# A change to a kernel

A Trainium2 kernel in raw Bass for eight cores. Each change is traced through the code before it is run; then its result is given, and at the end why.

## The inputs

From the reference program:

~~~python
kernel_name = 'mk_seq_preln_d2_jaxref_r8_445b5a'
~~~

The reference program's inputs, by name, type and shape, before any split over the cores:

~~~text
L0_attn_x: float32 [2, 2048, 128]
L0_attn_w_qkv: float32 [128, 384]
L0_attn_w_proj: float32 [128, 128]
L0_attn_b_proj: float32 [128]
L0_ffn_w_gate: float32 [352, 128]
L0_ffn_w_up: float32 [352, 128]
L0_ffn_w_down: float32 [128, 352]
L1_attn_la_wqs: float32 [16, 128, 64]
L1_attn_la_wks: float32 [16, 128, 64]
L1_attn_la_wvs: float32 [16, 128, 64]
L1_attn_la_pw: float32 [1024, 128]
L1_attn_la_pb: float32 [128]
L1_attn_la_g: float32 [128]
L1_attn_la_b: float32 [128]
L1_attn_lf_w1: float32 [128, 512]
L1_attn_lf_b1: float32 [512]
L1_attn_lf_w2: float32 [512, 128]
L1_attn_lf_b2: float32 [128]
L1_attn_lf_g: float32 [128]
L1_attn_lf_b: float32 [128]
L1_attn_sa_wqs: float32 [16, 128, 64]
L1_attn_sa_wks: float32 [16, 128, 64]
L1_attn_sa_wvs: float32 [16, 128, 64]
L1_attn_sa_pw: float32 [1024, 128]
L1_attn_sa_pb: float32 [128]
L1_attn_sa_g: float32 [128]
L1_attn_sa_b: float32 [128]
L1_attn_pf_w1: float32 [128, 512]
L1_attn_pf_b1: float32 [512]
L1_attn_pf_w2: float32 [512, 128]
L1_attn_pf_b2: float32 [128]
L1_attn_pf_g: float32 [128]
L1_attn_pf_b: float32 [128]
L1_ffn_Wqkv: float32 [6, 128, 3072]
L1_ffn_q_scale: float32 [6, 64]
L1_ffn_k_scale: float32 [6, 64]
L1_ffn_Wo: float32 [6, 1024, 128]
L1_ffn_ln_g: float32 [6, 128]
L1_ffn_ln_b: float32 [6, 128]
L1_ffn_W1: float32 [6, 128, 682]
L1_ffn_b1: float32 [6, 682]
L1_ffn_W2: float32 [6, 341, 128]
L1_ffn_b2: float32 [6, 128]
~~~

## The kernel

This version passes the check below. Parts that the changes do not touch are left out, as marked.

~~~python
from contextlib import ExitStack
import concourse.bass as bass
from concourse import mybir
from concourse.alu_op_type import AluOpType as ALU
import numpy as np
F32 = mybir.dt.float32
BF16 = mybir.dt.bfloat16
ACT = mybir.ActivationFunctionType
AX = mybir.AxisListType
P = 128
D = 128
BATCH, SEQ = 2, 2048
NCORES = 8
CPB = NCORES // BATCH
NT = SEQ // P
NTB = NT
CH = 4
NC = NT // CH
CW = CH * P
EPS = 1e-5
W32 = 32
NWIN = SEQ // W32
NTD = 6
# ... lines 24 to 28 left out
H0, HD0 = 16, 8
NPART = 3
PAIRS = ((0, 0), (0, 1), (1, 0), (1, 1), (0, 2), (2, 0))
HALF = 64
MROW = 32
HPG = 4
NG0 = H0 // HPG
QC = 512
H, HD = 16, 64
# ... lines 38 to 56 left out
class Kit:
# ... lines 58 to 61 left out
    def sb(self, name, shape, dt=F32):
        return self.ctx.enter_context(self.nc.sbuf_tensor(self.tag + name, shape, dt))
    def ps(self, name, shape, dt=F32):
        return self.ctx.enter_context(self.nc.psum_tensor(self.tag + name, shape, dt))
    def sem(self, name):
        self.sems.append(self.nc.alloc_semaphore(name=self.tag + name))
        return self.sems[-1]
# ... lines 69 to 77 left out
    for to, src in moves:
# ... lines 79 to 83 left out
        stored, loaded = k.sem("stored"), k.sem("loaded")
# ... lines 85 to 94 left out
        eps = k.sb("eps", [P, 1])
# ... lines 96 to 130 left out
def window_pass(nc, R, w, const, prefetch):
    W = W32
# ... lines 133 to 144 left out
        pS = k.ps("pS", [P, 2, 512])
# ... lines 146 to 163 left out
                nc.tensor.transpose(x_bank, R[:, t, :], const["ident"][:, :]).then_inc(x_T, 1)
# ... lines 165 to 173 left out
            def scores(t, r):
                if r == 0:
                    pe.wait_ge(t_sb, upto(t, 4))
                    pe.wait_ge(shifted, upto(t - 1))
                    pe.wait_ge(x_s, upto(min(t + 2, NT - 1)))
                    pe.wait_ge(y_sb, upto(t - 2))
                for i in range(HP):
                    for q in range(WPT):
                        lo = W * q
                        last = nc.tensor.matmul(pS[lo:lo + W, r, i * W:(i + 1) * W], qT[64 * r:64 * r + 64, i, lo:lo + W],
                                                kT[64 * r:64 * r + 64, i, lo:lo + W], start=True, stop=True,
                                                skip_group_check=True)
                if r == 1:
                    last.then_inc(scored, 1)
# ... lines 188 to 303 left out
def moments(nc, dve, st, mv, src, n=CH):
# ... lines 305 to 308 left out
        last = nc.vector.bn_aggr(mv[:, i, :], st[:, i, :])
    return last
def normalise(nc, dve, out, src, mv, sd, rs, n=CH):
# ... lines 312 to 314 left out
        last = nc.vector.tensor_scalar(out[:, i, :], src[:, i, :], mv[:, i, 0:1], rs[:, i:i + 1],
                                       ALU.subtract, ALU.mult)
    return last
def relu_pass(nc, tag, R, w, const, prefetch=(), n_chunks=NC, ch=CH, plain=None):
    AHEAD = min(3, n_chunks)
    NJ = F1 // P
    with ExitStack() as ctx:
# ... lines 322 to 334 left out
        py = k.ps("py", [P, CW])
# ... lines 336 to 357 left out
        def _(pe):
            def step(c, p):
                one = has(c - 1, n_chunks)
# ... lines 361 to 370 left out
                        last = nc.tensor.transpose(pa[:, i * P:(i + 1) * P], x1[:, c % (AHEAD + 1), i, :], const["ident"][:, :])
# ... lines 372 to 382 left out
        def _(act):
# ... lines 384 to 389 left out
            def step(c, p):
# ... lines 391 to 453 left out
def split_qkv_pass(nc, R, x, Vc, scratch, stacks, w, const, moves, fp4):
    with ExitStack() as ctx:
# ... lines 456 to 460 left out
        rest = k.sb("rest", [P, 2, CW])
        parts = k.sb("parts", [P, 2, 2, NPART, CW], BF16)
# ... lines 463 to 468 left out
        qk_ps, high, middle, split = k.sem("qk_ps"), k.sem("high"), k.sem("middle"), k.sem("split")
# ... lines 470 to 476 left out
        def first_stacks(half, r):
            cols = slice(half * SEQ // 2, (half + 1) * SEQ // 2)
            q = of_parity(scratch["q"][:, 0:HPG * HD0, cols], r)
            k2 = scratch["k"][0:HPG, :, cols].rearrange("(jj r) (a d) t -> r a d jj t", r=2, d=HD0)[r]
            lo, late = HALF * r, HALF * r + MROW + NPART
            places = [("q", q, (0, 0, 1, 1), (0, 2)), ("k", k2, (0, 1, 0, 1), (2, 0))]
            moves = []
            for name, parts_of, low, high in places:
                rows = [lo + HD0 * i for i in range(4)] + [late, late + HD0]
# ... lines 486 to 491 left out
        def _(pe):
# ... lines 493 to 496 left out
                    last = nc.tensor.transpose(pa[:, i * P:(i + 1) * P], xn[:, i, :], const["ident"][:, :])
# ... lines 498 to 501 left out
            for c in range(NC):
                pe.wait_ge(n_T, upto(c))
                pe.wait_ge(split, upto(c - 2))
# ... lines 505 to 516 left out
        def _(act):
            def first(c):
                act.wait_ge(momented, upto(c))
                nc.scalar.activation(sd[:, :], mv[:, :, 1], ACT.Sqrt, bias=const["eps"][:, 0:1]).then_inc(rooted, 1)
                act.wait_ge(n_ps, upto(c))
                act.wait_ge(v_ps, upto(c - 2))
                nc.scalar.copy(xnT[:, c % 2, :], pa[:, :]).then_inc(n_T, 1)
# ... lines 524 to 526 left out
            for c in range(NC):
                act.wait_ge(qk_ps, upto(c))
                act.wait_ge(written[c % 2], upto(c // 2 - 1, NW))
                nc.scalar.copy(parts[:, c % 2, :, 0, :], pqk[:, c % 2, :, :]).then_inc(high, 1)
# ... lines 531 to 538 left out
                if c == NC // 2:
                    for earlier in range(c):
                        parts_landed(act, earlier)
                    for to, src in first_stacks(0, 1):
                        act.dma_start(to, src).then_inc(odd_stacked, 16)
            for c in range(NC // 2, NC):
                parts_landed(act, c)
            for to, src in first_stacks(1, 1):
                act.dma_start(to, src).then_inc(odd_stacked, 16)
            act.wait_ge(fp4_in, 16 * len(fp4.moves))
# ... lines 549 to 551 left out
        def _(dve):
            nc.vector.memset(const["eps"][:, :], EPS).then_inc(eps_set, 1)
            nc.vector.memset(Vc[:, :, :, :, :], 1.0).then_inc(ones, 1)
            def norm(c):
                src = R[:, c * CH:(c + 1) * CH, :]
                dve.wait_ge(x_in[c], 16)
                moments(nc, dve, st, mv, src).then_inc(momented, 1)
                dve.wait_ge(rooted, upto(c))
                dve.wait_ge(n_ps, upto(c - 1))
                normalise(nc, dve, xn, src, mv, sd, rs).then_inc(n_sb, 1)
                dve.drain()
            norm(0)
            for c in range(NC):
# ... lines 565 to 567 left out
                dve.wait_ge(high, upto(c))
# ... lines 569 to 572 left out
                nc.vector.tensor_tensor(out=parts[:, p, :, 2, :], in0=rest[:, :, :], in1=parts[:, p, :, 1, :],
                                        op=ALU.subtract).then_inc(split, 1)
                dve.drain()
        @block.gpsimd
        def _(pool):
# ... lines 578 to 581 left out
            nc.gpsimd.memset(stacks["none"][:, :].bitcast(F32), 0.0)
            for lo in (MROW, HALF + MROW):
                pool.drain()
                nc.gpsimd.memset(stacks["q"][lo:lo + NPART].bitcast(F32), 0.0)
                pool.drain()
                nc.gpsimd.memset(stacks["k"][lo:lo + NPART].bitcast(F32), two_ones)
        @block.sync
        def _(sp):
            def load(c):
                tiles = slice(c * CH, (c + 1) * CH)
                sp.dma_start(R[:, tiles, :], x[c * CW:(c + 1) * CW, :].rearrange("(t p) f -> p t f", p=P)).then_inc(x_in[c], 16)
            load(0)
            sp.dma_start(const["ident"][:, :], const["ident_d"]).then_inc(ident_in, 16)
# ... lines 595 to 601 stand in the diff
            for to, src in fp4.moves:
                sp.dma_start(to, src).then_inc(fp4_in, 16)
            for c in range(NC):
                sp.wait_ge(split, upto(c))
                cols = slice(c * CW, (c + 1) * CW)
                sp.dma_start(scratch["q"][:, :, cols].rearrange("a p t -> p a t"),
                             parts[:, c % 2, 0, :, :]).then_inc(written[c % 2], 16)
                for a in range(NPART):
                    sp.dma_start(scratch["k"][:, a * HD0:(a + 1) * HD0, cols],
                                 parts[:, c % 2, 1, a, :]).then_inc(written[c % 2], 16)
                if c == NC // 2:
                    for earlier in range(c):
                        parts_landed(sp, earlier)
                    for to, src in first_stacks(0, 0):
                        sp.dma_start(to, src).then_inc(even_stacked, 16)
            for c in range(NC // 2, NC):
                parts_landed(sp, c)
            for to, src in first_stacks(1, 0):
                sp.dma_start(to, src).then_inc(even_stacked, 16)
            sp.wait_ge(rest_in, 16 * len(others))
            sp.wait_ge(even_stacked, 16 * 2 * len(first_stacks(0, 0)))
            sp.wait_ge(odd_stacked, 16 * 2 * len(first_stacks(0, 1)))
def full_attention_pass(nc, Vc, AO, scratch, stacks, const, fp4):
    qst, kst, vst = stacks["q"], stacks["k"], stacks["v"]
# ... lines 626 to 639 stand in the diff
        pS = k.ps("pS", [P, 4, 512])
# ... lines 641 to 781 stand in the diff
                bank_free(use)
                for qt in range(NQT):
# ... lines 784 to 873 stand in the diff
                dve.drain()
                o = bank(use).rearrange("p (a d) -> p a d", d=32)
                nc.vector.reciprocal(rs[:, :].unsqueeze(2), o[:, :, HD0:HD0 + 1])
                dve.drain()
                nc.vector.tensor_tensor(out=AO[:, n, :, :], in0=o[:, :, 0:HD0],
                                        in1=bcast(rs[:, :], HD0), op=ALU.mult).then_inc(o_out, 1)
            def round_weights():
                fp4_levels(nc, dve, fp4.ws[:, :, :], fp4.ax[:, :, :], fp4.n, fp4.buf, halved, lambda: None)
                dve.wait_ge(signed, 1)
                nc.vector.tensor_tensor(out=fp4.ws[:, :, :], in0=fp4.buf["lev"][:, :, :], in1=fp4.sg[:, :, :], op=ALU.mult)
# ... lines 884 to 889 stand in the diff
                    output(use)
def head_output_pass(nc, AO, R, w, const):
    NQ, NQT = SEQ // QC, QC // P
    with ExitStack() as ctx:
        k = Kit(nc, ctx, "ho_")
        at = k.sb("at", [P, 2, CH, D])
        aT = k.sb("aT", [P, 2, CW])
        pa, py = k.ps("pa", [P, 2, CW]), k.ps("py", [P, 2, CW])
# ... lines 898 to 905 left out
                    last = nc.tensor.transpose(pa[:, c % 2, i * P:(i + 1) * P], at[:, c % 2, i, :], const["ident"][:, :])
# ... lines 907 to 918 left out
        def _(act):
            def gather(c):
                act.wait_ge(a_ps, upto(c - 2))
                for g in range(NG0):
                    src = AO[:, g * NQ + c, :, :].rearrange("p (t j) d -> p t (j d)", j=HPG)
# ... lines 924 to 926 left out
            for c in range(NC):
# ... lines 928 to 931 left out
                nc.scalar.copy(aT[:, c % 2, :], pa[:, c % 2, :]).then_inc(a_T, 1)
        @block.vector
        def _(dve):
# ... lines 935 to 937 left out
            for c in range(NC):
                r4 = R[:, c * CH:(c + 1) * CH, :]
                dve.wait_ge(y_ps, upto(c))
                nc.vector.tensor_tensor(out=r4, in0=r4, in1=py[:, c % 2, :].rearrange("p (a n) -> p a n", n=D),
                                        op=ALU.add).then_inc(y_in, 1)
# ... lines 943 to 954 left out
        self.moves = [(self.ws[0:m, o + j * nbx:o + (j + 1) * nbx, :].rearrange("p a b -> p (a b)"), src[j * P:j * P + m, :])
                      for o, src in ((0, a["L0_ffn_w_gate"]), (3 * nbx, a["L0_ffn_w_up"]))
                      for j, m in enumerate(F_CHUNKS)]
# ... lines 958 to 961 left out
    nc.vector.tensor_reduce(bm, x, AX.X, ALU.max, apply_absolute_value=True)
# ... lines 963 to 982 left out
def fp4_pass(nc, R, fp4, const, prefetch=()):
    NBX, NBH = D // FB, F0 // FB
    FCH, ws = F_CHUNKS, fp4.ws
    with ExitStack() as ctx:
# ... lines 987 to 1007 left out
        py = k.ps("py", [P, CW])
# ... lines 1009 to 1033 left out
        def _(pe):
            def turn(c, i):
                pe.wait_ge(t_sb, upto(c, CH, i - 2 - CH + 1))
                for j, m in enumerate(FCH):
                    last = nc.tensor.transpose(pt[0:m, i % 2, j * P:(j + 1) * P], hq[:, i, j * P:j * P + m],
                                               const["ident"][:, :])
                last.then_inc(t_ps, 1)
# ... lines 1041 to 1048 left out
            def gates(c, tiles):
                pe.wait_ge(x_T, upto(c))
                for i in tiles:
                    first = c * CH + i < 2
# ... lines 1053 to 1067 left out
            for n, (m, of) in enumerate(weight_parts):
                if n >= 2:
                    pe.wait_ge(w_sb, n - 1)
                rows = of.shape[0]
                nc.tensor.transpose(pt[0:m, n % 2, 0:rows], of, const["ident"][0:rows, 0:rows]).then_inc(w_ps, 1)
# ... lines 1073 to 1087 left out
                        last = nc.tensor.transpose(pa[:, i * P:(i + 1) * P], xq[:, i, :], const["ident"][:, :])
                    last.then_inc(x_ps, 1)
        @block.scalar
        def _(act):
# ... lines 1092 to 1109 left out
            for c in range(NC + 2):
                now, one = has(c, NC), has(c - 1, NC)
# ... lines 1112 to 1146 left out
        def _(pool):
            def step(c, p):
# ... lines 1149 to 1157 left out
        def _(dve):
# ... lines 1159 to 1169 left out
            def step(c, p):
                if c >= 2 and has(c - 1, NC):
                    gated(c - 1, (0, 1))
                if has(c, NC):
                    src = R[:, c * CH:(c + 1) * CH, :]
# ... lines 1175 to 1206 left out
def row(a, n=P):
    return a.unsqueeze(0).broadcast_to([P, n])
def global_attention_stage(nc, X, fp4, a, scratch, const):
    with ExitStack() as ctx:
        k = Kit(nc, ctx, "A_")
        w = {"qkv": k.sb("qkv", [P, 3 * D]), "proj": k.sb("proj", [P, D]), "bias": k.sb("bias", [P, D])}
        AO = k.sb("AO", [P, NT, H0, HD0])
        Vc = k.sb("Vc", [P, NG0, NTB, HPG, HD0 + 1])
        moves = {"qkv": a["L0_attn_w_qkv"],
                 "others": [(w["proj"][:, :], a["L0_attn_w_proj"]), (w["bias"][:, :], row(a["L0_attn_b_proj"]))]}
        stacks = {"q": k.sb("qst", [P, 2, HPG // 2, SEQ], BF16), "k": k.sb("kst", [P, 2, HPG // 2, SEQ], BF16),
                  "v": k.sb("vst", [P, 2, NTB, HPG, 32]), "none": k.sb("none", [NPART, SEQ], BF16)}
# ... lines 1219 to 1247 left out
def across_pass(nc, E, Q, w, const, prefetch):
    NS, G = NT // 2, 4
    W = NWIN
# ... lines 1251 to 1263 left out
        pS = k.ps("pS", [P, 2, 512])
# ... lines 1265 to 1284 left out
                    last = nc.tensor.transpose(pt[:, X_BANK, i * P:(i + 1) * P], src, const["ident"][:, :])
# ... lines 1286 to 1300 left out
            def scores(s, r):
                if r == 0:
                    pe.wait_ge(t_sb, upto(s, NF))
                    pe.wait_ge(shifted, upto(s - 1))
                for i in range(HP):
                    for g in range(G):
                        last = nc.tensor.matmul(
                            pS[W32 * g:W32 * g + W32, r, i * W:(i + 1) * W], qT[64 * r:64 * r + 64, i, W32 * g:W32 * g + W32],
                            kT[64 * r:64 * r + 64, g // 2, i, W * (g % 2):W * (g % 2) + W], start=True, stop=True,
                            skip_group_check=True)
                if r == 1:
                    last.then_inc(scored, 1)
# ... lines 1313 to 1445 left out
        window_pass(nc, E, weights.w, const, prefetch=weights.feed("la", "lf") + prefetch)
# ... lines 1447 to 1449 left out
        across_pass(nc, E, Q, weights.w, const, prefetch=weights.feed("sa", "pf"))
# ... lines 1451 to 1473 left out
        moves = [(self.w1[:, :], a["L1_ffn_W1"][l]),
                 (self.w2[:, 0:2, :], w2[0:2 * P, :].rearrange("(c p) n -> p c n", p=P)),
                 (self.w2[0:JW2[2], 2, :], w2[2 * P:F2, :]),
                 (self.w2[ONE_ROW:ONE_ROW + 1, 2, :], a["L1_ffn_b2"][l:l + 1]),
                 (self.g[:, :], a["L1_ffn_ln_g"][l].unsqueeze(1)), (self.b[:, :], a["L1_ffn_ln_b"][l].unsqueeze(1))]
# ... lines 1479 to 1490 left out
def rotary_stage(nc, R, sets, tab, const):
# ... lines 1492 to 1497 left out
    W, SCALE = 2 * W32, 8.0
    with ExitStack() as ctx:
# ... lines 1500 to 1525 left out
        pS = k.ps("pS", [P, 2, 512])
# ... lines 1527 to 1534 left out
        s_ps, momented, ln_inverted, n_sb = k.sem("s_ps"), k.sem("momented"), k.sem("ln_inverted"), k.sem("n_sb")
# ... lines 1536 to 1540 left out
        turn = [("normed", 4), ("c0", 1), ("c1", 1), ("c2", 1), ("out", 3), ("c3", 1), ("down", 4), ("shift", 3), ("x", -1)]
        place = {use: i for i, (use, _) in enumerate(turn)}
# ... lines 1543 to 1545 left out
        def bank(use, t):
            return pt[:, slot(use, t) % 2, :]
# ... lines 1548 to 1589 left out
        def _(pe):
# ... lines 1591 to 1613 left out
            def scores(t, r):
                if r == 0:
                    pe.wait_ge(t_sb, upto(t, 4))
                    pe.wait_ge(k_next, upto(t - 1))
                    pe.wait_ge(shifted, upto(t - 1))
                    if has(t - 3, n_items):
                        pe.wait_ge(h_sb, upto(t - 3, NJ2))
                    for half in range(2):
                        rows = slice(64 * half, 64 * half + 64)
                        nc.tensor.matmul(pS[:, half, :], tab["spread"][rows, :],
                                         tab["mask"][rows, tile[t]:tile[t] + 1, :].broadcast_to([64, HP, W]),
                                         start=True, stop=False, skip_group_check=True)
                for i in range(HP):
                    for q in range(WPT):
                        lo = W32 * q
                        last = nc.tensor.matmul(
                            pS[lo:lo + W32, r, i * W:(i + 1) * W], qT[64 * r:64 * r + 64, i, lo:lo + W32],
                            kT[64 * r:64 * r + 64, t % 2, i, lo:lo + W], start=False, stop=True, skip_group_check=True)
                if r == 1:
                    last.then_inc(scored, 1)
# ... lines 1634 to 1667 left out
                nc.tensor.matmul(o[:, 0:64], const["ident"][:, :], mid[:, t % 4, 0:64], start=True, stop=True)
# ... lines 1669 to 1695 left out
            for t in range(n_items + 4):
                now, one, two, three, four = (has(t - i, n_items) for i in range(5))
# ... lines 1698 to 1736 left out
        def _(act):
# ... lines 1738 to 1742 left out
            def features(t, c):
# ... lines 1744 to 1746 left out
                src = bank(f"c{c}", t).rearrange("p (a n) -> p a n", n=P)
# ... lines 1748 to 1773 left out
            def exps(t):
                act.wait_ge(shifted, upto(t))
                act.wait_ge(scaled, upto(t - 1))
                nc.scalar.activation(pr[:, :], z[:, :], ACT.Exp, scale=SCALE).then_inc(exped, 1)
            def output(t):
# ... lines 1779 to 1782 left out
            def next_keys(t):
                act.wait_ge(t_sb, upto(t, 4))
                nc.scalar.activation(kT[:, (t + 1) % 2, :, 0:W32], kT[:, t % 2, :, P:P + W32], ACT.Copy,
                                     scale=tab["kfac"][:, 0:1]).then_inc(k_next, 1)
# ... lines 1787 to 1802 left out
            for t in range(n_items + 4):
                now, one, two, three, four = (has(t - i, n_items) for i in range(5))
# ... lines 1805 to 1841 left out
        def _(dve):
# ... lines 1843 to 1854 left out
            def rotate(t, c):
# ... lines 1856 to 1861 left out
                src = pj[:, c % 2, :].rearrange("p (h d) -> p h d", d=HD)
# ... lines 1863 to 1911 left out
            def fed(t):
                dve.wait_ge(f_ps, upto(t))
                nc.vector.tensor_tensor(out=R[:, tile[t], :], in0=mid[:, t % 4, :],
                                        in1=bank("down", t)[:, 0:D], op=ALU.add).then_inc(f_sb, 1)
            def row_moments(t):
                dve.wait_ge(s_ps, upto(t))
# ... lines 1918 to 1920 left out
            for t in range(-1, n_items + 4):
                now, one, two, three, four = (has(t - i, n_items) for i in range(5))
# ... lines 1923 to 1953 left out
        def _(pool):
# ... lines 1955 to 1991 left out
            for t in range(n_items + 2):
# ... lines 1993 to 2008 left out
                pool.wait_ge(added, upto(t, 4))
                pool.wait_ge(t_ps, upto(t - 1, 4))
                for c in range(4):
                    nc.gpsimd.tensor_tensor(
                        out=qn[:, c, :].rearrange("p (h d) -> p h d", d=HD),
                        in0=qc[:, c, :].rearrange("p (h d) -> p h d", d=HD),
# ... lines 2015 to 2028 stand in the diff
        tables = rotary_tables(rk)
        rotary = [RotaryWeights(nc, Kit(nc, ctx, f"D_{i}_"), a) for i in range(2)]
        Y = k.sb("Y", [P, NT, D])
        with ExitStack() as stage:
            window = WindowWeights(Kit(nc, stage, "C_"), a)
            fp4_pass(nc, X, fp4, const,
                     prefetch=window.attention("la", W32))
            add_norm_pass(nc, "n1_", X, Y, NT, False)
            window_stage(nc, Y, window, order, const,
                         table_moves(tables, a) + rotary[0].projections(0) + rotary[0].output(0) + rotary[0].feed(0))
        add_norm_pass(nc, "n2_", X, Y, NTD, True)
        rotary_stage(nc, Y, rotary, tables, const)
        add_pass(nc, X, Y)
# ... lines 2042 to 2044 left out
def host_tables(s):
# ... lines 2046 to 2048 left out
    half = np.arange(0, HD, 2, dtype=f32)
    inv_freq = (f32(1.0) / f32(10000.0) ** (half / f32(HD))).astype(f32)
    place = (first_window(s) * W32 + np.arange(NTD * P)) % SEQ
    freqs = place.astype(f32)[:, None] * inv_freq[None, :]
    base = (half.astype(np.float64) + 0.4 * HD) / (1.4 * HD)
    scale = base[None, :] ** ((p[:, None] - P // 2) / 16.0)
# ... lines 2055 to 2063 left out
    mask[:] = np.where((i < j) | (i > j + W32), -1e30, 0.0)[:, None, :]
    inner = np.ones((P, NTD))
    for t in np.flatnonzero(place[::P] == 0):
        mask[:W32, t, :W32] = -1e30
        mask[64:64 + W32, t, :W32] = -1e30
        inner[:, t] = 0.0
    shift = np.zeros((P, 3, P))
    shift[p[:-1], 0, p[1:]] = 1.0
    shift[P - 1, 1, 0] = 1.0
    shift[P - 1, 2, 0] = inner[0, 1]
    first = np.arange(P) < W32
    spread = np.where(((p % 64) < W32)[:, None], first[None, :], ~first[None, :]) * (p[:, None] % W32 == np.arange(P)[None, :] % W32)
    own = (p[:, None] % W32 == np.arange(NWIN)[None, :])
# ... lines 2077 to 2083 stand in the diff
        "c_kfac": np.tile(base ** (P / 16.0), 4).astype(f32)[:, None],
        "c_inner": inner.astype(f32),
        "c_shift": shift.astype(f32),
        "c_own64": own.astype(f32),
        "c_own32": own32.astype(f32),
    }
def kernel(**inputs):
# ... lines 2091 to 2093 left out
    weights = {n: np.ascontiguousarray(v) for n, v in inputs.items() if n != "L0_attn_x"}
    x = np.ascontiguousarray(inputs["L0_attn_x"])
# ... lines 2096 to 2106 left out
    for core in range(NCORES):
# ... lines 2108 to 2110 left out
        rows = min((NTD - 1) * P, SEQ - start)
        y[b, start + skip:start + rows] = result.results[core]["out"][skip:rows]
    return y
~~~

## The check

Each version is built for the chip and then run in the instruction-level simulator with its race detector on. The run must end, and the outputs must be finite and agree with the reference within bounds. A version can fail by a data race, a semaphore race, a deadlock, NaN or inf, wrong values, a read of memory that it has not written, or a refusal by the build. The simulator fills memory that was never written with NaN and refuses most reads of bytes that still belong to an earlier tile. The race detector takes semaphore waits and drains, with what follows from them, as order. Queue order serves between TensorE's matmuls and transposes, except in the row-tile case below; on another engine it does not order a compute instruction's write after an earlier compute instruction's read, whatever the distance. It also counts as data races, when nothing orders them, two engines on one PSUM bank and 32-partition quadrant, reads included; two matmuls from different row tiles of one tiling mode into one bank and quadrant; and two Pool instructions in which different Q7 cores both read or both write the same 16 partitions, the cores being counted from each operand's start partition. A wait on an engine's compute instruction covers its earlier compute instructions. Most reads of SBUF or PSUM bytes last written under another tensor's name are refused, padding included.

## Change 1, to the kernel above

~~~diff
--- before.py
+++ after.py
@@ -595,7 +595,7 @@
             sp.dma_start(w["qkv"][:, :], moves["qkv"]).then_inc(qkv_in, 16)
             for c in range(1, NC):
                 load(c)
-            others = [(const["identb"][:, :], const["identb_d"])] + moves["others"]
+            others = moves["others"]
             for to, src in others:
                 sp.dma_start(to, src).then_inc(rest_in, 16)
             sp.wait_ge(fp4_zeroed, 1)
@@ -626,14 +626,23 @@
     KT, NQ, NQT, NKB = NTB, SEQ // QC, QC // P, SEQ // 512
     NGRP = NG0
     STEPS = NGRP * NQ
-    NU = HPG * NQT * NKB
+    NROW = STEPS * NQT
+    PER_ROW = HPG * NKB - 2
+    FOLDED = 128
     K = len(PAIRS) * HD0 + NPART
+    ORDER = ("S00 S01 M1 S10 S11 M0 V0 M0 E1 M1 E0 V1 M1",
+             "S00 M0 S01 M1 S10 S11 V0 M1 V1",
+             "S00 S01 M0 M1 S10 S11 V0 M0 V1",
+             "S00 S01 M0 M1 S10 S11 V0 M0 V1")
     with ExitStack() as ctx:
         k = Kit(nc, ctx, "fa_")
         pe_ = k.sb("pexp", [P, 2, HPG, QC])
+        pair_out, excess = k.sb("pair", [P, 2, 512]), k.sb("excess", [P, 2, 256])
+        pair_max = k.sb("pair_max", [P, 2, 2, FOLDED])
         mxb = k.sb("mxb", [P, NQT, HPG, NKB])
         mx, mr = k.sb("mx", [P, NQT, HPG]), k.sb("mr", [P, NQT, HPG])
-        mpart = k.sb("mpart", [P, NQT, HPG, NPART], BF16)
+        mpart = k.sb("mpart", [P, NQT, 32], BF16)
+        mT = k.sb("mT", [P, NQT, 32], BF16)
         oS = k.sb("oS", [P, QC])
         rs = k.sb("rs", [P, NQT * HPG])
         pM = k.ps("pM", [P, 3, 512])
@@ -641,141 +650,196 @@
         pO = k.ps("pO", [P, 512])
         stacked = [[k.sem(f"stacked{p}_{j}") for j in range(HPG)] for p in range(2)]
         v_in, max_ps, max_sb, max_done = k.sem("v_in"), k.sem("max_ps"), k.sem("max_sb"), k.sem("max_done")
-        m_split, m_ps, m_row = k.sem("m_split"), k.sem("m_ps"), k.sem("m_row")
-        s_ps, e_sb, pv_done = k.sem("s_ps"), k.sem("e_sb"), k.sem("pv_done")
+        padded, m_split, turned, m_out = k.sem("padded"), k.sem("m_split"), k.sem("turned"), k.sem("m_out")
+        m_row = [k.sem(f"m_row{i}") for i in range(2 * NQT)]
+        pair_ps, pair_done, folded, pv_done = k.sem("pair_ps"), k.sem("pair_done"), k.sem("folded"), k.sem("pv_done")
         halved, signed = k.sem("halved"), k.sem("signed")
         o_sb, o_tp, o_out = k.sem("o_sb"), k.sem("o_tp"), k.sem("o_out")
         block = ctx.enter_context(nc.Block())
-        units = [(n, qt, 2 * jj + r, kb) for n in range(STEPS) for qt in range(NQT) for jj in range(HPG // 2)
-                 for kb in range(NKB) for r in (1, 0)]
-        LAST_OF_QT = (HPG - 2, NKB - 1)
-        LEAD, OUT_KT, ROW_LAG = 12, 1, 2
-        PER_HALF = 2
-        stream, opening, beside, closing = [], {}, {}, {}
-        def put(slot, use):
-            slot.append(len(stream))
-            stream.append(use)
-        first, rows_due = [], {}
-        for i, u in enumerate(units[0:NU + LEAD]):
-            put(first, ("unit",) + u)
-            qt, of_qt = divmod(i, NU // NQT)
-            if of_qt == LEAD // 2 and qt:
-                put(first, ("row", 0, qt - 1))
-        done = NU + LEAD
+        LEAD, PAIR_LEAD, PAIR_AT, TURN_LAG, OUT_KT = 20, 6, 4, 4, 1
+        order = [o.split() for o in ORDER]
+        halves = [int(tok[1]) for o in order for tok in o if tok[0] == "M"]
+        assert len(halves) == PER_ROW and halves.count(0) == PER_ROW // 2
+        def of_row(s):
+            left = {r: [(2 * jj + r, kb) for jj in range(HPG // 2) for kb in range(NKB) if (jj, kb) != (0, 0)]
+                    for r in range(2)}
+            return [(s,) + left[halves[(i - LEAD) % PER_ROW]].pop(0) for i in range(PER_ROW)]
+        units = [u for s in range(NROW) for u in of_row(s)]
+        ordinal = {u: i for i, u in enumerate(units)}
+        program = []
+        done = 0
+        def put_unit():
+            nonlocal done
+            if done < len(units):
+                program.append(("unit",) + units[done])
+                done += 1
+        def put_pair(s):
+            if s < NROW:
+                program.append(("pair", s))
+        put_pair(0)
+        while done < NQT * PER_ROW + LEAD:
+            if done % PER_ROW == PAIR_AT and done // PER_ROW + 1 < PAIR_LEAD:
+                put_pair(done // PER_ROW + 1)
+            put_unit()
         for n in range(STEPS):
             for kt in range(KT):
-                for use in rows_due.pop((n, kt), []):
-                    put(opening.setdefault((n, kt), []), use)
-                for hp in range(2):
-                    slot = beside.setdefault((n, kt, hp), [])
-                    for u in units[done:done + PER_HALF]:
-                        put(slot, ("unit",) + u)
-                        if u[2:] == LAST_OF_QT:
-                            rows_due.setdefault((n, kt + ROW_LAG), []).append(("row", u[0], u[1]))
-                    done += PER_HALF
+                for tok in order[kt % 4]:
+                    if tok[0] == "S":
+                        program.append(("score", n, kt, int(tok[1]), int(tok[2])))
+                    elif tok[0] == "V" and (n or kt):
+                        program.append(("times_v",) + ((n, kt - 1) if kt else (n - 1, KT - 1)) + (int(tok[1]),))
+                    elif tok == "E1":
+                        put_pair(n * NQT + kt // 4 + PAIR_LEAD)
+                    elif tok[0] == "M":
+                        put_unit()
                 if kt == OUT_KT and n:
-                    put(closing.setdefault((n, kt), []), ("output", n - 1))
-        last = []
-        put(last, ("output", STEPS - 1))
-        assert done >= len(units) and not rows_due
+                    program.append(("output", n - 1))
+        program += [("times_v", STEPS - 1, KT - 1, hp) for hp in range(2)] + [("output", STEPS - 1)]
+        assert done == len(units)
+        stream = [use for use in program if use[0] in ("unit", "output")]
         index = {use: i for i, use in enumerate(stream)}
-        ordinal = {u: i for i, u in enumerate(units)}
-        def pair(hp):
-            return slice(2 * hp, 2 * hp + 2)
+        pairs = [use for use in program if use[0] == "pair" or (use[0] == "score" and use[4] == 1)]
+        place = {("exp",) + use[1:4] if use[0] == "score" else use: i for i, use in enumerate(pairs)}
         def bank(use):
             return pM[:, index[use] % 3, :]
+        def pair_banks(i):
+            return slice(2 * (i % 2), 2 * (i % 2) + 2)
         def stack(j):
             lo = HALF * (j % 2)
             return slice(lo, lo + K)
         def max_rows(j):
             lo = HALF * (j % 2) + MROW
             return slice(lo, lo + NPART)
-        def load(eng, gi, heads):
-            par = gi % 2
-            for j in heads:
+        def stack_moves(gi):
+            par, moves = gi % 2, []
+            for j in range(HPG):
                 h, lo, jj = gi * HPG + j, HALF * (j % 2), j // 2
                 late = lo + MROW + NPART
                 q = scratch["q"][:, h * HD0:(h + 1) * HD0, :]
                 k2 = scratch["k"][h].rearrange("(a d) t -> a d t", d=HD0)
                 k = scratch["k"][h:h + 1]
-                moves = [(qst[lo:lo + 16, par, jj, :], q[0:1].broadcast_to([2, HD0, SEQ])),
-                         (qst[lo + 16:lo + 32, par, jj, :], q[1:2].broadcast_to([2, HD0, SEQ])),
-                         (qst[late:late + HD0, par, jj, :], q[0]),
-                         (qst[late + HD0:late + 2 * HD0, par, jj, :], q[2]),
-                         (kst[lo:lo + 32, par, jj, :], k[:, 0:2 * HD0, :].broadcast_to([2, 2 * HD0, SEQ])),
-                         (kst[late:late + HD0, par, jj, :], k2[2]),
-                         (kst[late + HD0:late + 2 * HD0, par, jj, :], k2[0])]
+                of_head = [(qst[lo:lo + 16, par, jj, :], q[0:1].broadcast_to([2, HD0, SEQ])),
+                           (qst[lo + 16:lo + 32, par, jj, :], q[1:2].broadcast_to([2, HD0, SEQ])),
+                           (qst[late:late + HD0, par, jj, :], q[0]),
+                           (qst[late + HD0:late + 2 * HD0, par, jj, :], q[2]),
+                           (kst[lo:lo + 32, par, jj, :], k[:, 0:2 * HD0, :].broadcast_to([2, 2 * HD0, SEQ])),
+                           (kst[late:late + HD0, par, jj, :], k2[2]),
+                           (kst[late + HD0:late + 2 * HD0, par, jj, :], k2[0])]
                 if gi >= 2:
-                    moves.append((qst[max_rows(j), par, jj, :], stacks["none"][0:NPART, :]))
-                assert len(moves) == N_MOVES + (gi >= 2)
-                for to, src in moves:
-                    eng.dma_start(to, src).then_inc(stacked[par][j], 16)
+                    of_head.append((qst[max_rows(j), par, jj, :], stacks["none"][0:NPART, :]))
+                assert len(of_head) == N_MOVES + (gi >= 2)
+                moves += [(j, to, src) for to, src in of_head]
+            return moves
         N_MOVES = 7
         def loaded(gi):
             return 16 * {1: N_MOVES, 2: N_MOVES + 1, 3: 2 * N_MOVES + 1}[gi]
         @block.sync
         def _(sp):
-            load(sp, 1, range(HPG))
-            for gi in range(2, NGRP):
-                sp.wait_ge(o_out, (gi - 1) * NQ)
-                load(sp, gi, range(HPG))
+            def load(gi, moves):
+                for j, to, src in moves:
+                    sp.dma_start(to, src).then_inc(stacked[gi % 2][j], 16)
+            def rows(s):
+                n, qt = divmod(s, NQT)
+                sp.wait_ge(turned, s + 1)
+                sp.dma_start(scratch["rows"][s], mT[:, qt, :]).then_inc(m_out, 16)
+                sp.wait_ge(m_out, 16 * (s + 1))
+                parts = scratch["rows"][s].rearrange("(g c) q -> c g q", g=4)
+                q0 = n % NQ * QC + qt * P
+                for r in range(2):
+                    for jj in range(HPG // 2):
+                        c = (2 * jj + r) * NPART
+                        sp.dma_start(qst[max_rows(r), n // NQ % 2, jj, q0:q0 + P].rearrange("c (g q) -> c g q", g=4),
+                                     parts[c:c + NPART]).then_inc(m_row[s % (2 * NQT)], 16)
+            load(1, stack_moves(1))
+            FIRST_ROW, OVER = NQT + 2, 8
+            for s in range(NROW):
+                rows(s)
+                gi, piece = divmod(s - FIRST_ROW, NQ * NQT)
+                gi += 2
+                if 2 <= gi < NGRP and piece < OVER:
+                    if piece == 0:
+                        sp.wait_ge(o_out, (gi - 1) * NQ)
+                    moves = stack_moves(gi)
+                    size = len(moves) // OVER
+                    load(gi, moves[piece * size:(piece + 1) * size])
         @block.gpsimd
         def _(pool):
             def take(gi):
                 nc.gpsimd.tensor_copy(vst[:, gi % 2, :, :, 0:HD0 + 1], Vc[:, gi, :, :, :]).then_inc(v_in, 1)
-            def split(n, qt):
-                pool.wait_ge(max_done, n * NQT + qt + 1)
-                pool.wait_ge(m_ps, max(n * NQT + qt + 1 - NQT, 0))
+            def split(s):
+                qt = s % NQT
+                pool.wait_ge(max_done, s + 1)
+                pool.wait_ge(turned, max(s + 1 - NQT, 0))
                 high, rest = mx[:, qt, :], mr[:, qt, :]
+                parts = mpart[:, qt, 0:HPG * NPART].rearrange("p (j i) -> p j i", i=NPART)
                 for i in range(NPART):
-                    last = nc.gpsimd.tensor_copy(mpart[:, qt, :, i], high)
+                    last = nc.gpsimd.tensor_copy(parts[:, :, i], high)
                     if i + 1 < NPART:
                         pool.drain()
-                        nc.gpsimd.tensor_tensor(out=rest, in0=high, in1=mpart[:, qt, :, i], op=ALU.subtract)
+                        nc.gpsimd.tensor_tensor(out=rest, in0=high, in1=parts[:, :, i], op=ALU.subtract)
                         pool.drain()
                         high = rest
                 last.then_inc(m_split, 1)
+            def fold(s):
+                pool.wait_ge(pair_done, place["pair", s] + 1)
+                for half, to in ((256, pair_out[:, :, 0:256]), (FOLDED, pair_max[:, s % 2, :, :])):
+                    one, other, over = pair_out[:, :, 0:half], pair_out[:, :, half:2 * half], excess[:, :, 0:half]
+                    nc.gpsimd.tensor_tensor(out=over, in0=other, in1=one, op=ALU.subtract)
+                    pool.drain()
+                    nc.gpsimd.tensor_scalar(over, over, 3e38, 0.0, ALU.min, ALU.max)
+                    pool.drain()
+                    last = nc.gpsimd.tensor_tensor(out=to, in0=one, in1=over, op=ALU.add)
+                    if half > FOLDED:
+                        pool.drain()
+                last.then_inc(folded, 1)
+            nc.gpsimd.memset(mpart[:, :, :], 0.0)
+            pool.drain()
             take(0)
             take(1)
-            for n in range(STEPS):
+            fold(0)
+            for s in range(NROW):
+                split(s)
+                if s + 1 < NROW:
+                    fold(s + 1)
+                n, qt = divmod(s, NQT)
                 gi = n // NQ
-                if n % NQ == 2 and 2 <= gi + 1 < NGRP:
-                    pool.wait_ge(o_out, gi * NQ)
+                if n % NQ == 2 and qt == 0 and 2 <= gi + 1 < NGRP:
+                    pool.wait_ge(o_out, (gi - 1) * NQ + NQ)
                     take(gi + 1)
-                for qt in range(NQT):
-                    split(n, qt)
             pool.wait_ge(halved, 1)
             nc.gpsimd.tensor_tensor(out=fp4.sg[:, :, :], in0=fp4.sg[:, :, :], in1=bcast(fp4.buf["hs"][:, :], FB),
                                     op=ALU.mult).then_inc(signed, 1)
         @block.tensor
         def _(pe):
+            seen = set()
             def bank_free(use):
                 if index[use] < 3:
                     return
                 what, *of = stream[index[use] - 3]
                 if what == "unit":
                     pe.wait_ge(max_sb, ordinal[tuple(of)] + 1)
-                elif what == "row":
-                    pe.wait_ge(m_row, of[0] * NQT + of[1] + 1)
                 else:
                     pe.wait_ge(o_out, of[0] + 1)
+            def product(to, s, j, kb):
+                n, qt = divmod(s, NQT)
+                gi, q0 = n // NQ, n % NQ * QC + qt * P
+                if gi and (gi, j) not in seen:
+                    seen.add((gi, j))
+                    pe.wait_ge(stacked[gi % 2][j], loaded(gi))
+                rows = stack(j)
+                return nc.tensor.matmul(to, qst[rows, gi % 2, j // 2, q0:q0 + P],
+                                        kst[rows, gi % 2, j // 2, kb * 512:(kb + 1) * 512], start=True, stop=True)
             def max_unit(use):
-                _, n, qt, j, kb = use
-                gi, q0 = n // NQ, n % NQ * QC + qt * P
-                if gi and (n % NQ, qt, kb) == (0, 0, 0):
-                    pe.wait_ge(stacked[gi % 2][j], loaded(gi))
                 bank_free(use)
-                rows = stack(j)
-                nc.tensor.matmul(bank(use), qst[rows, gi % 2, j // 2, q0:q0 + P],
-                                 kst[rows, gi % 2, j // 2, kb * 512:(kb + 1) * 512], start=True, stop=True).then_inc(max_ps, 1)
-            def max_row(use):
-                _, n, qt = use
-                pe.wait_ge(m_split, n * NQT + qt + 1)
-                bank_free(use)
-                for j in range(HPG):
-                    last = nc.tensor.matmul(bank(use)[max_rows(j), j // 2 * P:(j // 2 + 1) * P], mpart[:, qt, j, :],
-                                            const["identb"][:, :], start=True, stop=True)
-                last.then_inc(m_ps, 1)
+                product(bank(use), *use[1:]).then_inc(max_ps, 1)
+            def pair_free(i):
+                pe.wait_ge(pair_done, max(i - 1, 0))
+            def max_pair(use):
+                i = place[use]
+                pair_free(i)
+                for j in (1, 0):
+                    last = product(pS[:, 2 * (i % 2) + j, :], use[1], j, 0)
+                last.then_inc(pair_ps, 1)
             def turn_output(use):
                 n = use[1]
                 pe.wait_ge(o_sb, n + 1)
@@ -784,90 +848,80 @@
                     last = nc.tensor.transpose(bank(use)[:, qt * P:(qt + 1) * P], oS[:, qt * P:(qt + 1) * P],
                                                const["ident"][:, :])
                 last.then_inc(o_tp, 1)
-            def through_bank(i):
-                {"unit": max_unit, "row": max_row, "output": turn_output}[stream[i][0]](stream[i])
-            def scores(n, kt, hp):
+            def score(use):
+                _, n, kt, hp, r = use
                 par, q0 = n // NQ % 2, n % NQ * QC
-                slot = beside[n, kt, hp]
-                if kt == 0 and hp == 0:
-                    pe.wait_ge(m_row, (n + 1) * NQT)
-                pe.wait_ge(e_sb, max((n * KT + kt) * 2 + (hp - 1), 0))
-                for r in range(2):
-                    rows = stack(r)
-                    last = nc.tensor.matmul(pS[:, 2 * hp + r, :], kst[rows, par, hp, kt * P:(kt + 1) * P],
-                                            qst[rows, par, hp, q0:q0 + QC], start=True, stop=True)
-                    if r == 1:
-                        last.then_inc(s_ps, 1)
-                    for i in slot[r:r + 1]:
-                        through_bank(i)
-            def times_v(n, kt, hp):
+                i = place["exp", n, kt, hp]
+                if (kt, hp, r) == (0, 0, 0):
+                    for qt in range(NQT):
+                        pe.wait_ge(m_row[n % 2 * NQT + qt], 16 * HPG * (n // 2 + 1))
+                if r == 0:
+                    pair_free(i)
+                rows = stack(r)
+                last = nc.tensor.matmul(pS[:, 2 * (i % 2) + r, :], kst[rows, par, hp, kt * P:(kt + 1) * P],
+                                        qst[rows, par, hp, q0:q0 + QC], start=True, stop=True)
+                if r == 1:
+                    last.then_inc(pair_ps, 1)
+            def times_v(use):
+                _, n, kt, hp = use
                 if kt == 0 and hp == 0:
                     pe.wait_ge(v_in, n // NQ + 1)
                     pe.wait_ge(o_sb, n)
-                pe.wait_ge(e_sb, (n * KT + kt) * 2 + (hp + 1))
+                pe.wait_ge(pair_done, place["exp", n, kt, hp] + 1)
                 for j in (2 * hp, 2 * hp + 1):
                     last = nc.tensor.matmul(pO[32 * j:32 * j + 32, :], vst[:, n // NQ % 2, kt, j, :], pe_[:, kt % 2, j, :],
                                             start=(kt == 0), stop=(kt == KT - 1))
                 if hp == 1:
                     last.then_inc(pv_done, 1)
-            for i in first:
-                through_bank(i)
-            for n in range(STEPS):
-                for kt in range(KT):
-                    for i in opening.get((n, kt), []):
-                        through_bank(i)
-                    scores(n, kt, 0)
-                    scores(n, kt, 1)
-                    for hp in range(2):
-                        if kt:
-                            times_v(n, kt - 1, hp)
-                        elif n:
-                            times_v(n - 1, KT - 1, hp)
-                    for i in closing.get((n, kt), []):
-                        through_bank(i)
-            for hp in range(2):
-                times_v(STEPS - 1, KT - 1, hp)
-            for i in last:
-                through_bank(i)
+            step = {"unit": max_unit, "pair": max_pair, "output": turn_output, "score": score, "times_v": times_v}
+            for use in program:
+                step[use[0]](use)
         @block.scalar
         def _(act):
-            def rows(slot):
-                for i in slot:
-                    if stream[i][0] == "row":
-                        _, n, qt = stream[i]
-                        q0 = n % NQ * QC + qt * P
-                        act.wait_ge(m_ps, n * NQT + qt + 1)
-                        for r in range(2):
-                            last = nc.scalar.copy(qst[max_rows(r), n // NQ % 2, :, q0:q0 + P],
-                                                  bank(stream[i])[max_rows(r), 0:HPG // 2 * P].rearrange("p (j q) -> p j q", q=P))
-                        last.then_inc(m_row, 1)
             def output(n):
                 act.wait_ge(pv_done, (n + 1) * KT)
                 act.wait_ge(o_tp, n)
                 nc.scalar.copy(oS[:, :], pO[:, :]).then_inc(o_sb, 1)
+            def copy_pair(i, s):
+                act.wait_ge(pair_ps, i + 1)
+                act.wait_ge(folded, s)
+                nc.scalar.copy(pair_out[:, :, :], pS[:, pair_banks(i), :]).then_inc(pair_done, 1)
+            def exps(i, n, kt, hp):
+                act.wait_ge(pair_ps, i + 1)
+                act.wait_ge(pv_done, max(n * KT + (kt - 1), 0))
+                nc.scalar.activation(pe_[:, kt % 2, 2 * hp:2 * hp + 2, :], pS[:, pair_banks(i), :],
+                                     ACT.Exp, scale=float(HD0) ** -0.5).then_inc(pair_done, 1)
             nc.scalar.preload_act_table_set(EXP_SET)
-            rows(first)
-            for n in range(STEPS):
-                for kt in range(KT):
-                    rows(opening.get((n, kt), []))
-                    for hp in range(2):
-                        act.wait_ge(s_ps, (n * KT + kt) * 2 + (hp + 1))
-                        act.wait_ge(pv_done, max(n * KT + (kt - 1), 0))
-                        nc.scalar.activation(pe_[:, kt % 2, 2 * hp:2 * hp + 2, :], pS[:, pair(hp), :],
-                                             ACT.Exp, scale=float(HD0) ** -0.5).then_inc(e_sb, 1)
-                    if n and kt == 0:
+            for i, use in enumerate(pairs):
+                if use[0] == "pair":
+                    copy_pair(i, use[1])
+                else:
+                    _, n, kt, hp, _ = use
+                    exps(i, n, kt, hp)
+                    if n and (kt, hp) == (0, 1):
                         output(n - 1)
             output(STEPS - 1)
         @block.vector
         def _(dve):
             def maximum(use):
-                _, n, qt, j, kb = use
-                dve.wait_ge(max_ps, ordinal[n, qt, j, kb] + 1)
+                _, s, j, kb = use
+                n, qt = divmod(s, NQT)
+                i = ordinal[s, j, kb]
+                dve.wait_ge(max_ps, i + 1)
                 nc.vector.tensor_reduce(mxb[:, qt, j, kb:kb + 1], bank(use), AX.X, ALU.max).then_inc(max_sb, 1)
-                if (j, kb) == LAST_OF_QT:
+                if i % PER_ROW == PER_ROW - 1:
                     dve.drain()
-                    dve.wait_ge(m_split, max(n * NQT + qt + 1 - NQT, 0))
+                    dve.wait_ge(folded, s + 1)
+                    nc.vector.tensor_reduce(mxb[:, qt, 0:2, 0], pair_max[:, s % 2, :, :], AX.X, ALU.max)
+                    dve.drain()
+                    dve.wait_ge(m_split, max(s + 1 - NQT, 0))
                     nc.vector.tensor_reduce(mx[:, qt, :], mxb[:, qt, :, :], AX.X, ALU.max).then_inc(max_done, 1)
+                if i % PER_ROW == TURN_LAG - 1 and s:
+                    turn(s - 1)
+            def turn(s):
+                dve.wait_ge(m_split, s + 1)
+                dve.wait_ge(m_out, 16 * max(s + 1 - NQT, 0))
+                nc.vector.transpose(mT[:, s % NQT, :], mpart[:, s % NQT, :]).then_inc(turned, 1)
             def output(use):
                 n = use[1]
                 dve.wait_ge(o_tp, n + 1)
@@ -884,6 +938,8 @@
             for use in stream:
                 if use[0] == "unit":
                     maximum(use)
+                    if use == ("unit",) + units[-1]:
+                        turn(NROW - 1)
                 elif use[0] == "output":
                     if use[1] == STEPS - 1:
                         round_weights()
@@ -2015,14 +2071,15 @@
                         in1=bcast(rc[:, 8 * c:8 * c + 8], HD), op=ALU.mult).then_inc(normed, 1)
 def preln_program(nc, a, out):
     parts = {"q": nc.dram_tensor("q_parts", (NPART, P, SEQ), BF16).ap(),
-             "k": nc.dram_tensor("k_parts", (H0, NPART * HD0, SEQ), BF16).ap()}
+             "k": nc.dram_tensor("k_parts", (H0, NPART * HD0, SEQ), BF16).ap(),
+             "rows": nc.dram_tensor("max_rows", (H0 // HPG * NT, P, W32), BF16).ap()}
     order = nc.dram_tensor("reorder", (SEQ, D), F32).ap()
     with ExitStack() as ctx:
         k = Kit(nc, ctx, "")
         stored = k.sem("stored")
         X = k.sb("X", [P, NT, D])
-        const = {"ident": k.sb("ident", [P, P]), "identb": k.sb("identb", [P, P], BF16), "eps": k.sb("eps", [P, 1]),
-                 "ident_d": a["c_ident"], "identb_d": a["c_identb"]}
+        const = {"ident": k.sb("ident", [P, P]), "eps": k.sb("eps", [P, 1]),
+                 "ident_d": a["c_ident"]}
         fp4 = Fp4Weights(k, a)
         global_attention_stage(nc, X, fp4, a, parts, const)
         rk = Kit(nc, ctx, "T_")
@@ -2077,7 +2134,6 @@
     own32 = (p[:, None] % 32 == np.arange(32)[None, :])
     return {
         "c_ident": np.eye(P, dtype=f32),
-        "c_identb": np.eye(P).astype(bf16),
         "c_rot": rot.astype(f32),
         "c_mask": mask.astype(bf16),
         "c_spread": spread.astype(bf16),
~~~

### Trace

1. Hunks in order.
- split_qkv `others` loses the identb move.
- full_attention constants: NROW, PER_ROW, FOLDED and the ORDER strings. New SBUF: pair_out, excess, pair_max, mT; mpart is reshaped to `[P, NQT, 32]`.
- Semaphores: `m_row` is now a list of 8. New are padded, turned, m_out, pair_ps, pair_done and folded; m_ps, s_ps and e_sb go.
- Program building: units per row, pairs, scores, times_v and outputs in one list.
- Sync queue: `rows(s)` sends mT to DRAM and on to the qst max rows; stack loads are cut into 8 pieces between rows.
- Pool: fold and split. PE: product, max_pair, score. ACT: copy_pair, exps. DVE: folded maxima and `turn`.
- preln_program adds scratch "rows" and drops identb; the host table goes too.

2. Sizes. SEQ=2048 and QC=512 give NQ=4, NQT=4, NKB=4. NGRP=16/4=4, STEPS=16, NROW=64, PER_ROW=14. `max_rows` is (4*16, 128, 32), so 64 entries for s=0..63. K = 6*8+3 = 51, so the stacks cover 0..50 and 64..114. PSUM: pM 3 + pS 4 + pO 1 = 8 banks. The M tokens in ORDER: the first string has M1 M0 M0 M1 M1, the second M0 M1 M1, the third M0 M1 M0, the fourth M0 M1 M0. That is 14, with seven zeros, so the assertion holds.

3. Does the turned block land right? The VectorE transpose works on 32×32 blocks (the Trainium skill, VectorE: DVE Perf Modes), so mT[32g+c, q] = mpart[32g+q, c]. `"(g c) q -> c g q", g=4` makes c=32, and `parts[c:c+NPART]` with c=(2*jj+r)*3 picks head j's three parts; the destination 128 columns split as 4×32. Columns 12..31 of mpart are set by `nc.gpsimd.memset(mpart[:, :, :], 0.0)` and a drain before the first split, so every byte read is written. The layout is right.

4. Can fold race? Fold 0 waits pair_done for pair 0. The ACT copy for s waits `folded` >= s before overwriting pair_out. `pair_max[:, s % 2]` is rewritten by fold(s+2), which follows split(s+1), which waits max_done >= s+2; the VectorE read for row s lies earlier on that engine, so its completion is covered. The excess buffer is drained between its uses, and split has drains between folds. Closed.

5. mpart, mT and mx reuse. Split s waits `turned` >= s-3, after the transpose of row s-4. `turn(s)` waits m_split s+1, and m_out 16*(s-3), so the store of mT slot s-4 has landed. mx is rewritten after `m_split` >= s-3. These hold.

6. Could m_row counts mix? Each row adds 4 DMAs × 16 = 64 to m_row[s % 8]. Score (n,0,0,0) waits 64*(n//2+1) on m_row[n%2*4+qt]. Row s+8 shares the semaphore; when step n starts, 56*(n+1)+20 units are issued, while row 4(n+2) needs its units up to 56*(n+2)+14. Those come later on PE than step n's wait, so its increments cannot meet that wait. Fine for the semaphore.

7. Start-up on PE. The opening program puts pair 0, then 56+20=76 units, with pairs 1..5 at done = 4, 18, 32, 46, 60. Pair 5 has i=5 and waits pair_done >= 4, needing copy 3, so folded 3, so split(1), so max_done 2: units up to 28, already issued. `turn(3)` runs at unit 59 (59 % 14 = 3), inside the 76. So rows 0..3 can be turned, and the Sync queue's rows(0..3) give m_row[0..3]=64. Score step 0 starts.

8. Sync queue, first trips. After `load(1, stack_moves(1))` the loop does `rows(s)` and then `gi, piece = divmod(s - FIRST_ROW, NQ * NQT)` with FIRST_ROW = NQT+2 = 6 and divisor 16, then `gi += 2`.
- s=0: divmod(-6,16)=(-1,10), gi=1, nothing.
- s=5: (-1,15), gi=1, nothing.
- s=6: (0,0), gi=2, piece=0. `2 <= gi < NGRP` and `piece < OVER` hold, so `sp.wait_ge(o_out, (gi - 1) * NQ)` waits for o_out >= 4.

9. Question: can o_out reach 4 while the Sync queue stands at s=6? o_out grows by 1 per `output(n)`, at `op=ALU.mult).then_inc(o_out, 1)`. Four means outputs 0..3. Output 1 needs `pv_done` from step 1, hence scores of step 1. The first of these, (1,0,0,0), waits for qt=0..3 on `m_row[n % 2 * NQT + qt]` = m_row[4..7] >= 64*(1//2+1) = 64. m_row[7] is raised only by rows(7) (s % 8 = 7), first at s=7. That is issued by the same Sync queue after the wait of s=6. No other engine increments m_row.

10. How far do the others get? PE finishes step 0 up to kt=15 and stops at score (1,0,0,0); output(0) is placed at n=1, kt=1, behind it, so o_out stays at 0. `bank_free` and the outputs give no way around. VectorE waits for more units, Pool for max_done. The Sync queue waits for 4. The cycle is PE step 1 → m_row[7] → Sync queue → o_out 4 → PE steps 1, 2 and 3.

11. Check of the sign: would the opposite reading of group gi rescue it? Group 2 needs its stack only for row 32, and parity 0 stays in use until step 3 ends, so the wait of 4 itself is right. Its place at s=6 is 16 rows too early, since output 3 stands at step 4, kt=1, when row 16 and more must have passed. With gi=3 the placement would be s=22 with a wait for 8, equally early. The wait cannot be passed on any schedule.

12. Other places. Removed identb: its printed uses (the load and the old row matmul) go with it, and `rest_in` counts `len(others)`; left-out lines cannot be judged. `padded` is allocated and never waited on, harmless. pS pair banks: `pair_free(i)` waits pair_done >= i-1, so the ACT read of i-2 is over. pe_ parity waits pv_done. The WAR on qst max rows is held by max_done, with the paired products covered through `folded`. No race is seen before s=6.

13. Weighing. The printed operands are legal and the early orderings close; the one finding is certain and needs no particular timing. The forecast is a deadlock in the first full attention pass: the Sync queue waiting for o_out 4 before rows(7), PE waiting for m_row[7].

Verdict before the run: it deadlocks (chance of passing: 3 in 100).

### Result

The version deadlocked.

~~~text
DeadlockException: Deadlock detected!
simulate(): machine quiescent with 13 timeline(s) still parked — deadlock:
  Core 0: DVE waits for PE, PE waits for SP, SP waits for DVE.
  Core 0: DVE is stuck at I-9840 (TensorReduce, kernel.py:911): fa_max_ps (Sem110) is 132 and must be >= 133. PE I-2947 (Matmult, kernel.py:830) would add 1, but comes 3 instructions after I-2943, where PE is stuck; 763 more instructions would add to it.
  Core 0: PE is stuck at I-2943 (EventSemaphore, just before kernel.py:861): fa_m_row7 (Sem124) is 0 and must be >= 64. SP I-513 (DMACopy, kernel.py:751) would add 16, but comes 5 instructions after I-506, where SP is stuck; 31 more instructions would add to it.
  Core 0: SP is stuck at I-506 (DMACop
~~~

## Trying a fix

Steps 8 to 10 found it: fa_m_row7 is 0 of 64, PE stuck there at I-2943, DVE's fa_max_ps at 132 of 133; SP's I-506 entry is cut. Group 2's wait must follow rows(19); `gi += 1` puts it at s=22, group 3's at s=38.

~~~diff
--- before.py
+++ after.py
@@ -756,5 +756,5 @@
                 rows(s)
                 gi, piece = divmod(s - FIRST_ROW, NQ * NQT)
-                gi += 2
+                gi += 1
                 if 2 <= gi < NGRP and piece < OVER:
                     if piece == 0:
~~~

At s=22 rows 16 to 19 are out, so step 4 and output 3 can run and o_out reaches 4. The eight pieces end at s=29, whose turn needs 424 units; row 32's units start at 448 and its pair after about 440, so the loads arrive without a cycle. Group 3 repeats this 16 rows later. The risk is a fault in steps 1 to 15 that the deadlock hid; the counts and orderings recounted hold. Chance of passing: 88 in 100.

The patched version passed the check.

The run confirms that `gi += 1` removes the deadlock and that no second fault showed behind it in the simulator; the patched version was not run on a chip. It is a cure: each reload keeps its `o_out` guard and its eight pieces, and falls 16 rows later. The fold, the transposed rows and the `m_row` counts stay, so nothing of the change is given up. By the same `divmod`, raising `FIRST_ROW` by 16 and leaving `gi += 2` would give the same placement; that form was not run.

## Why change 1 failed

The rule comes from the code: the Sync queue runs in program order, so a wait may not precede DMAs on that queue without which the count it waits for cannot be reached.

Before the change ScalarE raised `m_row` with `nc.scalar.copy`, so a Sync wait for `o_out` held back only stack loads.

A chip would likely hang too. The cycle lies in real semaphore waits, which the Trainium skill's page on debugging hangs lists as unsatisfiable waits.

The trace in hindsight. The forecast was right, and by the real cause. Steps 8 to 10 decided it, and they hold.

Step 11 gives the distance as 16 rows. That is the shift of the repair, from s = 6 to s = 22. The least shift is 13 rows, because output 3 needs `rows(19)`. The same holds for the placement it names for gi = 3: output 7 needs `rows(35)`, 13 rows after s = 22. In the patched version that group falls at s = 38.

Step 12 rested partly on left-out lines for identb. The patched version keeps that removal, the fold and the `m_row` counts, which settles those doubts for the simulator only.

To carry over. When reloads guarded by a consumer's count are interleaved into the queue that also feeds that consumer, compute the loop index at which each guard falls. Check that every feed needed to reach the count is issued before it.
